# A change to a kernel

A Trainium2 kernel in raw Bass. Each change is traced through the code before it is run; then its result is given, and at the end why.

## The inputs

From the reference program:

~~~python
kernel_name = 'mk_conv_seq_d2_conv_nhwc256_r4_a34858'
~~~

The reference program's inputs, by name, type and shape:

~~~text
x: float32 [16, 16, 16, 64]
L0_conv_w_theta: float32 [64, 8]
L0_conv_w_phi: float32 [64, 8]
L0_conv_w_g: float32 [64, 32]
L0_conv_w_o: float32 [32, 64]
L0_conv_b_o: float32 [64]
L0_conv_sigma: float32 []
L1_conv_W_in: float32 [256, 64]
L1_conv_conv_w: float32 [128, 1, 4]
L1_conv_conv_b: float32 [128]
L1_conv_W_x: float32 [48, 128]
L1_conv_W_dt: float32 [128, 16]
L1_conv_b_dt: float32 [128]
L1_conv_A_log: float32 [128, 16]
L1_conv_Dp: float32 [128]
L1_conv_W_out: float32 [64, 128]
L1_conv_rms_w1: float32 [64]
L1_conv_rms_wf: float32 [64]
L1_conv_ln_w: float32 [64]
L1_conv_ln_b: float32 [64]
~~~

## The kernel

This version passes the check below. Parts that the changes do not touch are left out, as marked.

~~~python
import concourse.bass as bass
from concourse import mybir
from contextlib import ExitStack
F32 = mybir.dt.float32
BF16 = mybir.dt.bfloat16
ALU = mybir.AluOpType
ACT = mybir.ActivationFunctionType
AX = mybir.AxisListType
IMAGES, SIDE, C = 16, 16, 64
L = SIDE * SIDE
POOLED = L // 4
KEY, VAL = C // 8, C // 2
I = 2 * C
N = 16
R = 16
TAPS = 4
DIRS = 4
T = DIRS * L
HALF = T // 2
CHUNKS = L // 128
PADDED = L + 4
EPS = 1e-5
COPIES = 3
SPLIT_ROWS = 32 * COPIES
C_ROW = SPLIT_ROWS
A_RING, H_RING, C_RING = 4, 8, 4
LAG = 3
EXP_LN, SILU = "natural_log_exp_and_others", "silu_and_others"
THETA, PHI, G = 0, 32, 64
class Image:
    def __init__(self, pair, offset):
        self.pair, self.offset = pair, offset
        self.num = 2 * pair + offset
        self.buf = offset % 2
    def __add__(self, d):
        return Image(self.pair, self.offset + d)
def at_least(eng, sem, value):
    if not isinstance(value, int) or value > 0:
        eng.wait_ge(sem, value)
def all_at_least(eng, *waits):
    values = [v if isinstance(v, int) else eng.snap(eng.to_reg(v)) for _, v in waits]
    for (sem, _), value in zip(waits, values):
        at_least(eng, sem, value)
def build(nc, a, out):
    ctx = ExitStack()
    with ctx:
        def sb(name, shape, dt=F32):
            return ctx.enter_context(nc.sbuf_tensor(name, shape, dt))
        def ps(name, shape):
            return ctx.enter_context(nc.psum_tensor(name, shape, F32))
        def sem(name):
            return ctx.enter_context(nc.semaphore(name))
        ident = sb("ident", [128, 128])
# ... lines 54 to 61 left out
        w_conv = sb("w_conv", [128, 2, I])
# ... lines 63 to 66 left out
        diag_d = sb("diag_d", [I, I])
# ... lines 68 to 70 left out
        w_bc = sb("w_bc", [I, C_ROW + N])
# ... lines 72 to 97 left out
        x2 = [sb(f"x2_{q}", [128, L]) for q in range(2)]
# ... lines 99 to 102 left out
        xpad = sb("xpad", [128, DIRS, PADDED])
        u = [sb(f"u_{q}", [I, T]) for q in range(2)]
        gate = [sb(f"gate_{q}", [I, L]) for q in range(2)]
        x2l = [sb(f"x2l_{q}", [128, CHUNKS * C]) for q in range(2)]
# ... lines 107 to 139 left out
        ps_y = ps("ps_y", [128, T])
        ps_w = ps("ps_w", [128, T])
        w0, w1 = ps_w[:, 0:HALF], ps_w[:, HALF:T]
        c_dram = [nc.dram_tensor(f"c_dram_{q}", [N, T], F32, kind="Internal").ap() for q in range(2)]
# ... lines 144 to 168 left out
        padded = sem("padded")
        conv_done = sem("conv_done")
# ... lines 171 to 183 left out
        bc_mm = sem("bc_mm")
        hi_done = sem("hi_done")
        c_rows_done = sem("c_rows_done")
# ... lines 187 to 189 left out
        lo_done = sem("lo_done")
        c_stored = sem("c_stored")
        x2l_ps = sem("x2l_ps")
        x2l_done = sem("x2l_done")
# ... lines 194 to 202 left out
        hid_done = sem("hid_done")
# ... lines 204 to 226 left out
        def grid(view):
            return view.rearrange("p (h w) -> p h w", h=SIDE)
# ... lines 229 to 260 left out
        N_LOADS = len(loads) + len(gapped_loads)
        block = ctx.enter_context(nc.Block())
        def program(eng, setup, attend, project, steps, finish):
            setup()
            first = Image(0, 0)
            for part in attend(first):
                part()
            for part in project(first):
                part()
            for part in attend(first + 1):
                part()
            steps(first, None, first + 1, first + 2)
            steps(first + 1, first, first + 2, first + 3)
            with eng.Fori(0, (IMAGES - 4) // 2) as pair:
                for offset in (2, 3):
                    b = Image(pair, offset)
                    steps(b, b + -1, b + 1, b + 2)
            last = Image(0, IMAGES - 1)
            steps(last + -1, last + -2, last, None)
            steps(last, last + -1, None, None)
            for part in finish(last):
                part()
        @block.sync
        def _(sp):
            def setup():
                for dst, src in loads:
                    sp.dma_start(dst, src).then_inc(weights_in, 16)
                sp.wait_ge(gaps_zeroed, 2)
                for dst, src in gapped_loads:
                    sp.dma_start(dst, src).then_inc(weights_in, 16)
            def load_x(j):
                all_at_least(sp, (xb_done, j.num), (qkv_done, j.num))
                sp.wait_ge(weights_ready, 1)
                for half in range(2):
                    sp.dma_start(xt[C * half:C * half + C, :], a["x_t"][j.num, :, :]).then_inc(x_loaded, 16)
            def store_c(j):
                all_at_least(sp, (c_rows_done, j.num + 1), (products, N * (j.num - 1)))
                sp.dma_start(c_dram[j.buf], c_rows[C_ROW:C_ROW + N, :]).then_inc(c_stored, 16)
            def load_c(b, n):
                stored_c = [(c_stored, 16 * (b.num + 1))] if n == 0 else []
                all_at_least(sp, *stored_c, (products, N * b.num + n - C_RING + 1))
                sp.dma_start(c_all[n % C_RING][:, :], c_dram[b.buf][n, :].partition_broadcast(128)
                             ).then_inc(c_loaded[n % C_RING], 16)
            def store_out(j):
                sp.wait_ge(ofin_done, j.num + 1)
                sp.wait_ge(weights_ready, 1)
                sp.dma_start(out[j.num, :, :].rearrange("(k p) c -> p k c", p=128), ofin[:, :, :]
                             ).then_inc(stored, 16)
            def attend(j):
                return [lambda: load_x(j)]
            def project(j):
                return [lambda: store_c(j)]
            def finish(j):
                return [lambda: store_out(j)]
            def steps(b, done, coming, later):
                for n in range(N):
                    load_c(b, n)
                    if n == 8 and later:
                        load_x(later)
                    if n == 14 and coming:
                        store_c(coming)
                    if n == 15 and done:
                        store_out(done)
            program(sp, setup, attend, project, steps, finish)
            sp.wait_ge(stored, 16 * IMAGES)
        @block.tensor
        def _(pe):
            mm = nc.tensor.matmul
            def setup():
                pe.wait_ge(weights_in, 16 * N_LOADS)
                mm(w0[:, 0:I], w_x_dt[:, :], w_dt[:, :], start=True, stop=True).then_inc(step_w_done, 1)
                pe.wait_ge(weights_ready, 1)
            def qkv(j):
                pe.wait_ge(x_loaded, 32 * (j.num + 1))
                at_least(pe, lo_done, j.num)
                mm(w0[:, 0:L], w_qkv[:, :], xt[:, :], start=True, stop=True).then_inc(qkv_done, 1)
            def scores(j):
                pe.wait_ge(pooled_done, j.num + 1)
                for k in range(CHUNKS):
                    mm(w0[:, POOLED * k:POOLED * (k + 1)], theta[:, 128 * k:128 * (k + 1)], phi_p[:, :],
                       start=True, stop=True)
                mm(w0[0:POOLED, 2 * C:4 * C], g_p[:, :], w_o2[:, :], start=True, stop=True
                   ).then_inc(scores_done, 1)
            def attn_turn(j):
                pe.wait_ge(attn_done, j.num + 1)
                pe.wait_ge(gw_done, j.num + 1)
                for k in range(CHUNKS):
                    last = mm(w0[0:POOLED, 128 * k:128 * (k + 1)], attn[:, k, :], ident[:, :], start=True, stop=True)
                last.then_inc(attn_t_ps, 1)
            def attn_out(j):
                pe.wait_ge(attn_t_done, j.num + 1)
                pe.wait_ge(gw_done, j.num + 1)
                mm(w0[:, L:2 * L], gw[:, :], attn_t[:, :], start=True, stop=True).then_inc(o_done, 1)
            def x2_turn(j):
                pe.wait_ge(x2_done, j.num + 1)
                for k in range(CHUNKS):
                    last = mm(w0[:, L + C * k:L + C * (k + 1)], x2[j.buf][0:C, 128 * k:128 * (k + 1)], ident[0:C, 0:C],
                              start=True, stop=True)
                last.then_inc(x2l_ps, 1)
            def mean_square(j):
                pe.wait_ge(x2sq_done, j.num + 1)
                mm(w0[:, 0:L], mean_w[:, :], x2sq[:, :], start=True, stop=True).then_inc(ms_done, 1)
            def conv(j, half):
                pe.wait_ge(padded, 2 * DIRS * j.num + DIRS * (half + 1))
                if half == 0:
                    pe.wait_ge(x2l_done, j.num + 1)
                else:
                    at_least(pe, hid_done, j.num - 1)
                for tap2 in range(2):
                    mm(ps_w[:, HALF * half:HALF * (half + 1)], w_conv[:, tap2, :],
                       xpad[:, 2 * half:2 * half + 2, 2 * tap2:2 * tap2 + L],
                       start=(tap2 == 0), stop=(tap2 == 1)).then_inc(conv_done, 1)
            def gate_proj(j):
                pe.wait_ge(u_done, 2 * j.num + 1)
                mm(w0[:, 0:L], w_gate[:, :], xn[j.buf][:, :], start=True, stop=True).then_inc(gate_mm, 1)
            def step_proj(j):
                pe.wait_ge(gate_done, j.num + 1)
                pe.wait_ge(u_done, 2 * (j.num + 1))
                for half in range(2):
                    last = mm(ps_w[:, HALF * half:HALF * (half + 1)], w_step[:, :],
                              u[j.buf][:, HALF * half:HALF * (half + 1)], start=True, stop=True)
                last.then_inc(step_mm, 1)
            def bc_proj(j):
                pe.wait_ge(relx_done, j.num + 1)
                for half in range(2):
                    last = mm(ps_w[0:C_ROW + N, HALF * half:HALF * (half + 1)], w_bc[:, :],
                              u[j.buf][:, HALF * half:HALF * (half + 1)], start=True, stop=True)
                last.then_inc(bc_mm, 1)
            def b_rest(j, level):
                rows = 32 * (COPIES - level)
                pe.wait_ge(hi_done if level == 1 else mid_done, j.num + 1)
                for half in range(2):
                    last = mm(ps_w[0:rows, HALF * half:HALF * (half + 1)], neg_ident[0:SPLIT_ROWS, 0:rows],
                              b_parts[j.buf][:, HALF * half:HALF * (half + 1)], start=False, stop=True,
                              skip_group_check=True)
                last.then_inc(rest1_mm if level == 1 else rest2_mm, 1)
            def out_proj(j):
                pe.wait_ge(yg_done, DIRS * (j.num + 1))
                if j.offset < IMAGES - 1:
                    pe.wait_ge(lo_done, j.num + 2)
                at_least(pe, hid_done, j.num)
                for d in range(DIRS):
                    for k in range(CHUNKS):
                        m = CHUNKS * d + k
                        last = mm(w1[:, C * m:C * (m + 1)], yg[:, d, 128 * k:128 * (k + 1)], w_out[:, :],
                                  start=True, stop=True)
                last.then_inc(out_mm, 1)
            def spread_b(b, n):
                if n == 0:
                    pe.wait_ge(lo_done, b.num + 1)
                at_least(pe, scans, N * b.num + n - 1)
                for half in range(2):
                    last = mm(ps_b[n % 2][:, HALF * half:HALF * (half + 1)], pick_b[:, n, :],
                              b_parts[b.buf][:, HALF * half:HALF * (half + 1)], start=True, stop=True)
                last.then_inc(b_all_done, 1)
            def skip(b):
                for half in range(2):
                    mm(ps_y[:, HALF * half:HALF * (half + 1)], diag_d[:, :],
                       u[b.buf][:, HALF * half:HALF * (half + 1)], start=False, stop=False)
            def sum_state(b, n):
                pe.wait_ge(products, N * b.num + n + 1)
                if n == 0:
                    at_least(pe, yg_done, DIRS * b.num)
                for half in range(2):
                    last = mm(ps_y[:, HALF * half:HALF * (half + 1)], ident[:, :],
                              state[n % H_RING][:, HALF * half:HALF * (half + 1)],
                              start=(n == 0), stop=(n == N - 1))
                last.then_inc(sums, 1)
            def attend(j):
                return [lambda: qkv(j)]
            def project(j):
                return [lambda g=g: g(j) for g in (scores, attn_turn, attn_out, x2_turn, mean_square)] + [
                    lambda: conv(j, 0), lambda: conv(j, 1), lambda: gate_proj(j), lambda: step_proj(j),
                    lambda: bc_proj(j), lambda: b_rest(j, 1), lambda: b_rest(j, 2)]
            def finish(j):
                return [lambda n=n: sum_state(j, n) for n in range(N - LAG, N)] + [lambda: out_proj(j)]
            def steps(b, done, coming, later):
                spread_b(b, 0)
                for n in range(N):
                    if n < N - 1:
                        spread_b(b, n + 1)
                    if n > LAG:
                        sum_state(b, n - LAG)
                    elif n < LAG and done:
                        sum_state(done, N - LAG + n)
                    if n == 0 and coming:
                        scores(coming)
                    if n == 2 and coming:
                        attn_turn(coming)
                    if n == 3 and coming:
                        attn_out(coming)
                    if n == LAG:
                        sum_state(b, 0)
                    if n == 4 and done:
                        out_proj(done)
                    if n == 5 and coming:
                        x2_turn(coming)
                        mean_square(coming)
                    if n == 6:
                        skip(b)
                    if n in (7, 8) and coming:
                        conv(coming, n - 7)
                    if n == 9 and coming:
                        gate_proj(coming)
                    if n == 10 and coming:
                        step_proj(coming)
                    if n == 11 and coming:
                        bc_proj(coming)
                    if n == 13 and coming:
                        b_rest(coming, 1)
                    if n == 14 and coming:
                        b_rest(coming, 2)
                    if n == 15 and later:
                        qkv(later)
            program(pe, setup, attend, project, steps, finish)
        @block.scalar
        def _(act):
            f = nc.scalar.activation
            def setup():
                act.wait_ge(weights_in, 16 * N_LOADS)
                act.preload_act_table_set(EXP_LN)
                f(a_exp[:, :], a_log[:, :], ACT.Exp).then_inc(a_exp_done, 1)
                act.wait_ge(weights_ready, 1)
            def add_bias(j):
                act.wait_ge(x_loaded, 32 * (j.num + 1))
                at_least(act, x2_done, j.num)
                f(xb[:, :], xt[:, :], ACT.Identity, bias=sigma_b[:, :]).then_inc(xb_done, 1)
            def softmax_exp(j):
                act.wait_ge(nmax_done, j.num + 1)
                at_least(act, attn_done, j.num)
                for k in range(CHUNKS):
                    last = f(esc[:, k, :], w0[:, POOLED * k:POOLED * (k + 1)], ACT.Exp, bias=nmax[:, k:k + 1],
                             accum_out=esum[:, k:k + 1])
                last.then_inc(esc_done, 1)
            def attn_copy(j):
                act.wait_ge(attn_t_ps, j.num + 1)
                at_least(act, o_done, j.num)
                f(attn_t[:, :], w0[0:POOLED, 0:L], ACT.Copy).then_inc(attn_t_done, 1)
            def square(j):
                act.wait_ge(x2_done, j.num + 1)
                at_least(act, ms_done, j.num)
                f(x2sq[:, :], x2[j.buf][0:C, :], ACT.Square).then_inc(x2sq_done, 1)
            def rms_inverse(j):
                act.wait_ge(ms_done, j.num + 1)
                f(ln1[:, :], w0[:, 0:L], ACT.Ln, bias=eps[:, :]).then_inc(ln1_done, 1)
                at_least(act, xn_done, j.num)
                act.wait_ge(ln1_done, j.num + 1)
                f(rinv1[:, :], ln1[:, :], ACT.Exp, scale=-0.5).then_inc(rinv1_done, 1)
            def pad(j):
                act.wait_ge(xn_done, j.num + 1)
                at_least(act, conv_done, 4 * j.num)
                for d in range(DIRS):
                    f(grid(xpad[0:C, d, 3:3 + L]), ordered(xn[j.buf][0:C, :], d), ACT.Copy).then_inc(padded, 1)
                    f(grid(xpad[C:, d, 2:2 + L]), ordered(xn[j.buf][C:, :], d), ACT.Copy).then_inc(padded, 1)
            def conv_silu(j):
                act.preload_act_table_set(SILU)
                act.wait_ge(conv_done, 4 * j.num + 2)
                at_least(act, sums, N * (j.num - 1))
                at_least(act, du_done, j.num - 1)
                f(u[j.buf][:, 0:HALF], w0, ACT.Silu, bias=conv_b[:, :]).then_inc(u_done, 1)
                act.wait_ge(conv_done, 4 * (j.num + 1))
                f(u[j.buf][:, HALF:T], w1, ACT.Silu, bias=conv_b[:, :]).then_inc(u_done, 1)
            def gate_silu(j):
                act.wait_ge(gate_mm, j.num + 1)
                at_least(act, yg_done, DIRS * (j.num - 1))
                f(gate[j.buf][:, :], w0[:, 0:L], ACT.Silu).then_inc(gate_done, 1)
                act.preload_act_table_set(EXP_LN)
            def softplus_in(j):
                act.wait_ge(step_mm, j.num + 1)
                f(absx[:, :], ps_w[:, :], ACT.Abs, bias=b_dt[:, :]).then_inc(absx_done, 1)
                at_least(act, soft_done, j.num)
                f(relx[:, :], ps_w[:, :], ACT.Relu, bias=b_dt[:, :]).then_inc(relx_done, 1)
            def softplus_exp(j):
                act.wait_ge(absx_done, j.num + 1)
                at_least(act, rest_done, j.num)
                f(expx[:, :], absx[:, :], ACT.Exp, scale=-1.0).then_inc(expx_done, 1)
                act.wait_ge(expx_done, j.num + 1)
                f(onex[:, :], expx[:, :], ACT.Identity, bias=one[:, :]).then_inc(onex_done, 1)
            def softplus_ln(j):
                act.wait_ge(onex_done, j.num + 1)
                f(lnx[:, :], onex[:, :], ACT.Ln).then_inc(lnx_done, 1)
            def b_hi(j):
                act.wait_ge(bc_mm, j.num + 1)
                at_least(act, b_all_done, N * (j.num - 1))
                f(b_parts[j.buf][:, :], ps_w[0:SPLIT_ROWS, :], ACT.Copy).then_inc(hi_done, 1)
            def c_copy(j):
                act.wait_ge(bc_mm, j.num + 1)
                at_least(act, c_stored, 16 * j.num)
                f(c_rows[C_ROW:C_ROW + N, :], ps_w[C_ROW:C_ROW + N, :], ACT.Copy).then_inc(c_rows_done, 1)
            def b_mid(j):
                act.wait_ge(rest1_mm, j.num + 1)
                f(b_parts[j.buf][0:64, :], ps_w[0:64, :], ACT.Copy).then_inc(mid_done, 1)
            def b_lo(j):
                act.wait_ge(rest2_mm, j.num + 1)
                f(b_parts[j.buf][0:32, :], ps_w[0:32, :], ACT.Copy).then_inc(lo_done, 1)
            def decays(b, n):
                if n == 0:
                    act.wait_ge(step_done, b.num + 1)
                at_least(act, scans, N * b.num + n - A_RING + 1)
                f(decay[n % A_RING][:, :, 1:L], step[b.buf][:, :].rearrange("p (d t) -> p d t", d=DIRS)[:, :, 1:L],
                  ACT.Exp, scale=a_neg[:, n:n + 1]).then_inc(decay_done, 1)
            def hid_inverse(j):
                act.wait_ge(hid_done, j.num + 1)
                at_least(act, hln_done, j.num)
                for d in range(DIRS):
                    for k in range(CHUNKS):
                        m = CHUNKS * d + k
                        last = f(hidsq[:, m, :], hid[:, d, C * k:C * (k + 1)], ACT.Square, accum_out=hsum[:, m:m + 1])
                last.then_inc(hsum_done, 1)
                act.wait_ge(hsum_done, j.num + 1)
                f(hln[:, :], hsum[:, :], ACT.Ln, bias=eps[:, :], scale=1.0 / C).then_inc(hln_done, 1)
                act.wait_ge(hln_done, j.num + 1)
                at_least(act, hnorm_done, j.num)
                f(hinv[:, :], hln[:, :], ACT.Exp, scale=-0.5).then_inc(hinv_done, 1)
            def out_inverse(j):
                act.wait_ge(ovar_done, j.num + 1)
                f(oln[:, :], ovar[:, :], ACT.Ln, bias=eps[:, :], scale=1.0 / C).then_inc(oln_done, 1)
                act.wait_ge(oln_done, j.num + 1)
                at_least(act, onorm_done, j.num)
                f(oinv[:, :], oln[:, :], ACT.Exp, scale=-0.5).then_inc(oinv_done, 1)
            def attend(j):
                return []
            def project(j):
                return [lambda g=g: g(j) for g in (
                    add_bias, softmax_exp, attn_copy, square, rms_inverse, pad, conv_silu, gate_silu, softplus_in,
                    softplus_exp, b_hi, c_copy, softplus_ln, b_mid, b_lo)]
            def finish(j):
                return [lambda g=g: g(j) for g in (hid_inverse, out_inverse)]
            def steps(b, done, coming, later):
                for n in range(N):
                    decays(b, n)
                    if n == 3 and coming:
                        add_bias(coming)
                        softmax_exp(coming)
                    if n == 4 and coming:
                        attn_copy(coming)
                    if n == 6 and coming:
                        square(coming)
                    if n == 6 and done:
                        hid_inverse(done)
                    if n == 7 and coming:
                        rms_inverse(coming)
                    if n == 8 and coming:
                        pad(coming)
                    if n == 11 and coming:
                        conv_silu(coming)
                        gate_silu(coming)
                    if n == 12 and done:
                        out_inverse(done)
                    if n == 13 and coming:
                        softplus_in(coming)
                        softplus_exp(coming)
                        b_hi(coming)
                        softplus_ln(coming)
                    if n == 14 and coming:
                        c_copy(coming)
                        b_mid(coming)
                    if n == 15 and coming:
                        b_lo(coming)
            program(act, setup, attend, project, steps, finish)
        @block.gpsimd
        def _(pool):
            tt = nc.gpsimd.tensor_tensor
            def setup():
                nc.gpsimd.memset(w_bc[:, :], 0.0).then_inc(gaps_zeroed, 1)
                nc.gpsimd.memset(xpad[:, :, :], 0.0).then_inc(zeroed, 1)
                for r in range(A_RING):
                    nc.gpsimd.memset(decay[r][:, :, 0:1], 0.0).then_inc(zeroed, 1)
                pool.wait_ge(weights_ready, 1)
            def soft_sum(j):
                pool.wait_ge(lnx_done, j.num + 1)
                pool.wait_ge(relx_done, j.num + 1)
                at_least(pool, step_done, j.num)
                tt(soft[:, :], lnx[:, :], relx[:, :], ALU.add).then_inc(soft_done, 1)
            def soft_add(j):
                pool.wait_ge(soft_done, j.num + 1)
                pool.wait_ge(rest_done, j.num + 1)
                at_least(pool, decay_done, N * (j.num - 1))
                at_least(pool, du_done, j.num - 1)
                tt(step[j.buf][:, :], soft[:, :], lost[:, :], ALU.add).then_inc(step_done, 1)
            def product(b, n):
                pool.wait_ge(scans, N * b.num + n + 1)
                pool.wait_ge(c_loaded[n % C_RING], 16 * ((N // C_RING) * b.num + n // C_RING + 1))
                tt(state[n % H_RING][:, :], state[n % H_RING][:, :], c_all[n % C_RING][:, :], ALU.mult
                   ).then_inc(products, 1)
            def hid_norm(j):
                pool.wait_ge(hinv_done, j.num + 1)
                at_least(pool, osum_done, j.num)
                h8 = hid[:, :, :].rearrange("p d (k c) -> p (d k) c", c=C)
                tt(hnorm[:, :, :], h8, hinv[:, :].unsqueeze(2).broadcast_to([128, DIRS * CHUNKS, C]), ALU.mult
                   ).then_inc(hnorm_done, 1)
            def out_average(j):
                pool.wait_ge(osum_done, j.num + 1)
                at_least(pool, ocen_done, j.num)
                tt(oavg[:, :, :], osum[:, :, :], wf4_rows[:, :].unsqueeze(1).broadcast_to([128, CHUNKS, C]), ALU.mult
                   ).then_inc(oavg_done, 1)
            def out_square(j):
                pool.wait_ge(ocen_done, j.num + 1)
                at_least(pool, ovar_done, j.num)
                tt(osq[:, :, :], ocen[:, :, :], ocen[:, :, :], ALU.mult).then_inc(osq_done, 1)
# ... lines 661 to 671 left out
            def attend(j):
                return []
            def project(j):
                return [lambda g=g: g(j) for g in (soft_sum, soft_add)]
            def finish(j):
                return [lambda g=g: g(j) for g in (hid_norm, out_average, out_square, out_norm)]
            def steps(b, done, coming, later):
                for n in range(N):
                    product(b, n)
                    if n == 7 and done:
                        hid_norm(done)
                    if n == 8 and done:
                        out_average(done)
                    if n == 9 and done:
                        out_square(done)
                    if n == 11 and done:
                        out_norm(done)
                    if n == 12 and coming:
                        soft_sum(coming)
                    if n == 13 and coming:
                        soft_add(coming)
            program(pool, setup, attend, project, steps, finish)
        @block.vector
        def _(dve):
            v = nc.vector
            def setup():
                v.memset(mean_w[:, :], 1.0 / C).then_inc(zeroed, 1)
# ... lines 699 to 715 left out
                dve.wait_ge(zeroed, A_RING + 5)
                v.tensor_copy(w_step[:, :], w0[:, 0:I]).then_inc(weights_ready, 1)
                dve.wait_ge(weights_ready, 1)
            def pool2x2(dst, src):
# ... lines 720 to 722 left out
            def pooling(j):
                dve.wait_ge(qkv_done, j.num + 1)
                at_least(dve, scores_done, j.num)
                pool2x2(phi_p[:, :], w0[PHI:PHI + KEY, 0:L])
                pool2x2(g_p[:, :], w0[G:G + VAL, 0:L])
                v.tensor_copy(theta[:, :], w0[THETA:THETA + KEY, 0:L]).then_inc(pooled_done, 1)
            def row_max(j):
                dve.wait_ge(scores_done, j.num + 1)
                at_least(dve, o_done, j.num)
                v.tensor_copy(gw[:, :], w0[0:POOLED, 2 * C:4 * C]).then_inc(gw_done, 1)
                at_least(dve, esc_done, j.num)
                v.tensor_reduce(nmax[:, :], w0[:, 0:CHUNKS * POOLED].rearrange("p (k m) -> p k m", k=CHUNKS), AX.X,
                                ALU.max, negate=True).then_inc(nmax_done, 1)
            def attn_norm(j):
                dve.wait_ge(esc_done, j.num + 1)
                v.reciprocal(erec[:, :], esum[:, :]).then_inc(erec_done, 1)
                dve.wait_ge(erec_done, j.num + 1)
                at_least(dve, attn_t_ps, j.num)
                v.tensor_tensor(attn[:, :, :], esc[:, :, :], erec[:, :].unsqueeze(2).broadcast_to([128, CHUNKS, POOLED]),
                                ALU.mult).then_inc(attn_done, 1)
            def residual(j):
                dve.wait_ge(o_done, j.num + 1)
                dve.wait_ge(xb_done, j.num + 1)
                at_least(dve, x2l_ps, j.num - 1)
                v.scalar_tensor_tensor(x2[j.buf][:, :], w0[:, L:2 * L], sigma[:, :], xb[:, :], ALU.mult, ALU.add
                                       ).then_inc(x2_done, 1)
            def rms(j):
                dve.wait_ge(rinv1_done, j.num + 1)
                dve.wait_ge(x2_done, j.num + 1)
                at_least(dve, gate_mm, j.num - 1)
                at_least(dve, padded, 2 * DIRS * (j.num - 1))
                v.tensor_tensor(xn[j.buf][:, :], x2[j.buf][:, :], rinv1[:, :], ALU.mult).then_inc(xn_done, 1)
            def soft_rest(j):
                dve.wait_ge(onex_done, j.num + 1)
                at_least(dve, step_done, j.num)
                v.scalar_tensor_tensor(lost[:, :], onex[:, :], 1.0, expx[:, :], ALU.subtract, ALU.subtract, reverse1=True
                                       ).then_inc(rest_done, 1)
            def scan_weight(j):
                dve.wait_ge(step_done, j.num + 1)
                dve.wait_ge(u_done, 2 * (j.num + 1))
                at_least(dve, input_done, N * (j.num - 1))
                v.tensor_tensor(du[j.buf][:, :], step[j.buf][:, :], u[j.buf][:, :], ALU.mult).then_inc(du_done, 1)
            def x2_copy(j):
                dve.wait_ge(x2l_ps, j.num + 1)
                at_least(dve, hid_done, j.num - 1)
                v.tensor_copy(x2l[j.buf][:, :], w0[:, L:L + CHUNKS * C]).then_inc(x2l_done, 1)
            def scan(b, n):
                if n == 0:
                    dve.wait_ge(du_done, b.num + 1)
                dve.wait_ge(b_all_done, N * b.num + n + 1)
                v.tensor_tensor(ps_b[n % 2][:, :], du[b.buf][:, :], ps_b[n % 2][:, :], ALU.mult
                                ).then_inc(input_done, 1)
                dve.wait_ge(input_done, N * b.num + n + 1)
                dve.wait_ge(decay_done, N * b.num + n + 1)
                at_least(dve, sums, N * b.num + n - H_RING + 1)
                v.tensor_tensor_scan(state[n % H_RING][:, :], decay[n % A_RING][:, :, :].rearrange("p d t -> p (d t)"),
                                     ps_b[n % 2][:, :], 0.0, ALU.mult, ALU.add).then_inc(scans, 1)
            def gated(j):
                dve.wait_ge(sums, N * (j.num + 1))
                dve.wait_ge(gate_done, j.num + 1)
                at_least(dve, out_mm, j.num)
                for d in range(DIRS):
                    v.tensor_tensor(grid(yg[:, d, :]), ordered(ps_y[:, L * d:L * (d + 1)], d), grid(gate[j.buf][:, :]),
                                    ALU.mult).then_inc(yg_done, 1)
            def hidden(j):
                dve.wait_ge(out_mm, j.num + 1)
                dve.wait_ge(x2l_done, j.num + 1)
                at_least(dve, hnorm_done, j.num)
                v.tensor_tensor(hid[:, :, :], w1.rearrange("p (d x) -> p d x", d=DIRS),
                                x2l[j.buf][:, :].unsqueeze(1).broadcast_to([128, DIRS, CHUNKS * C]), ALU.add
                                ).then_inc(hid_done, 1)
            def dir_sum(j):
                dve.wait_ge(hnorm_done, j.num + 1)
                at_least(dve, oavg_done, j.num)
                v.tensor_reduce(osum[:, :, :].rearrange("p k c -> p (k c)"),
                                hnorm[:, :, :].rearrange("p (d k) c -> p (k c) d", d=DIRS), AX.X, ALU.add
                                ).then_inc(osum_done, 1)
            def centre(j):
                dve.wait_ge(oavg_done, j.num + 1)
                v.tensor_reduce(omean[:, :], oavg[:, :, :], AX.X, ALU.add).then_inc(omean_done, 1)
                dve.wait_ge(omean_done, j.num + 1)
                at_least(dve, onorm_done, j.num)
                v.scalar_tensor_tensor(ocen[:, :, :], omean[:, :].unsqueeze(2).broadcast_to([128, CHUNKS, C]), -1.0 / C,
                                       oavg[:, :, :], ALU.mult, ALU.add).then_inc(ocen_done, 1)
            def variance(j):
                dve.wait_ge(osq_done, j.num + 1)
                at_least(dve, oln_done, j.num)
                v.tensor_reduce(ovar[:, :], osq[:, :, :], AX.X, ALU.add).then_inc(ovar_done, 1)
            def attend(j):
                return []
            def project(j):
                return [lambda g=g: g(j) for g in (pooling, row_max, attn_norm, residual, rms, x2_copy, soft_rest,
                                                   scan_weight)]
            def finish(j):
                return [lambda g=g: g(j) for g in (gated, hidden, dir_sum, centre, variance)]
            def steps(b, done, coming, later):
                for n in range(N):
                    scan(b, n)
                    if n == 0 and coming:
                        pooling(coming)
                    if n == 1 and coming:
                        row_max(coming)
                    if n == 2 and coming:
                        attn_norm(coming)
                    if n == 3 and done:
                        gated(done)
                    if n == 4 and coming:
                        residual(coming)
                    if n == 5 and done:
                        hidden(done)
                    if n == 6 and coming:
                        rms(coming)
                        x2_copy(coming)
                    if n == 8 and done:
                        dir_sum(done)
                    if n == 9 and done:
                        centre(done)
                    if n == 10 and done:
                        variance(done)
                    if n == 13 and coming:
                        soft_rest(coming)
                    if n == 15 and coming:
                        scan_weight(coming)
            program(dve, setup, attend, project, steps, finish)
def kernel(x, L0_conv_w_theta, L0_conv_w_phi, L0_conv_w_g, L0_conv_w_o, L0_conv_b_o, L0_conv_sigma, L1_conv_W_in,
           L1_conv_conv_w, L1_conv_conv_b, L1_conv_W_x, L1_conv_W_dt, L1_conv_b_dt, L1_conv_A_log, L1_conv_Dp,
           L1_conv_W_out, L1_conv_rms_w1, L1_conv_rms_wf, L1_conv_ln_w, L1_conv_ln_b):
    import numpy as np
    import concourse.bacc as bacc
    from concourse.bass_utils import run_bass_kernel_spmd
    x = np.asarray(x)
    arrays = {
# ... lines 855 to 863 left out
        "onehot": np.tile(np.eye(32, N, dtype=np.float32), (COPIES, 1)),
# ... lines 865 to 867 left out
    aps = {name: nc.dram_tensor(f"in_{name}", v.shape, mybir.dt.from_np(v.dtype), kind="ExternalInput").ap()
           for name, v in arrays.items()}
    out = nc.dram_tensor("out", (IMAGES, L, C), F32, kind="ExternalOutput").ap()
# ... lines 871 to 874 left out
~~~

## The check

Each version is built for the chip and then run in the instruction-level simulator with its race detector on. The run must end, and the outputs must be finite and agree with the reference within bounds. A version can fail by a data race, a semaphore race, a deadlock, NaN or inf, wrong values, a read of memory that it has not written, or a refusal by the build. The simulator fills memory that was never written with NaN and refuses most reads of bytes that still belong to an earlier tile.

## Change 1, to the kernel above

~~~diff
--- before.py
+++ after.py
@@ -24,7 +24,9 @@
 SPLIT_ROWS = 32 * COPIES
 C_ROW = SPLIT_ROWS
 A_RING, H_RING, C_RING = 4, 8, 4
-LAG = 3
+SUM_BEFORE = {6: (1,), 8: (3,), 9: (4,), 13: (8, 9), 15: (12,)}
+SUM_AFTER = {2: (0,), 6: (2,), 9: (5,), 10: (6,), 11: (7,), 13: (10,), 14: (11,)}
+SUM_NEXT = {0: (13,), 1: (14, 15)}
 EXP_LN, SILU = "natural_log_exp_and_others", "silu_and_others"
 THETA, PHI, G = 0, 32, 64
 class Image:
@@ -317,7 +319,7 @@
                     load_c(b, n)
                     if n == 8 and later:
                         load_x(later)
-                    if n == 14 and coming:
+                    if n == 15 and coming:
                         store_c(coming)
                     if n == 15 and done:
                         store_out(done)
@@ -332,7 +334,7 @@
                 pe.wait_ge(weights_ready, 1)
             def qkv(j):
                 pe.wait_ge(x_loaded, 32 * (j.num + 1))
-                at_least(pe, lo_done, j.num)
+                at_least(pe, c_rows_done, j.num)
                 mm(w0[:, 0:L], w_qkv[:, :], xt[:, :], start=True, stop=True).then_inc(qkv_done, 1)
             def scores(j):
                 pe.wait_ge(pooled_done, j.num + 1)
@@ -360,16 +362,16 @@
             def mean_square(j):
                 pe.wait_ge(x2sq_done, j.num + 1)
                 mm(w0[:, 0:L], mean_w[:, :], x2sq[:, :], start=True, stop=True).then_inc(ms_done, 1)
-            def conv(j, half):
-                pe.wait_ge(padded, 2 * DIRS * j.num + DIRS * (half + 1))
-                if half == 0:
-                    pe.wait_ge(x2l_done, j.num + 1)
-                else:
-                    at_least(pe, hid_done, j.num - 1)
-                for tap2 in range(2):
-                    mm(ps_w[:, HALF * half:HALF * (half + 1)], w_conv[:, tap2, :],
-                       xpad[:, 2 * half:2 * half + 2, 2 * tap2:2 * tap2 + L],
-                       start=(tap2 == 0), stop=(tap2 == 1)).then_inc(conv_done, 1)
+            def conv(j, half, tap2):
+                if tap2 == 0:
+                    pe.wait_ge(padded, 2 * DIRS * j.num + DIRS * (half + 1))
+                    if half == 0:
+                        pe.wait_ge(x2l_done, j.num + 1)
+                    else:
+                        at_least(pe, hid_done, j.num - 1)
+                mm(ps_w[:, HALF * half:HALF * (half + 1)], w_conv[:, tap2, :],
+                   xpad[:, 2 * half:2 * half + 2, 2 * tap2:2 * tap2 + L],
+                   start=(tap2 == 0), stop=(tap2 == 1)).then_inc(conv_done, 1)
             def gate_proj(j):
                 pe.wait_ge(u_done, 2 * j.num + 1)
                 mm(w0[:, 0:L], w_gate[:, :], xn[j.buf][:, :], start=True, stop=True).then_inc(gate_mm, 1)
@@ -380,12 +382,10 @@
                     last = mm(ps_w[:, HALF * half:HALF * (half + 1)], w_step[:, :],
                               u[j.buf][:, HALF * half:HALF * (half + 1)], start=True, stop=True)
                 last.then_inc(step_mm, 1)
-            def bc_proj(j):
+            def bc_proj(j, half):
                 pe.wait_ge(relx_done, j.num + 1)
-                for half in range(2):
-                    last = mm(ps_w[0:C_ROW + N, HALF * half:HALF * (half + 1)], w_bc[:, :],
-                              u[j.buf][:, HALF * half:HALF * (half + 1)], start=True, stop=True)
-                last.then_inc(bc_mm, 1)
+                mm(ps_w[0:C_ROW + N, HALF * half:HALF * (half + 1)], w_bc[:, :],
+                   u[j.buf][:, HALF * half:HALF * (half + 1)], start=True, stop=True).then_inc(bc_mm, 1)
             def b_rest(j, level):
                 rows = 32 * (COPIES - level)
                 pe.wait_ge(hi_done if level == 1 else mid_done, j.num + 1)
@@ -397,7 +397,7 @@
             def out_proj(j):
                 pe.wait_ge(yg_done, DIRS * (j.num + 1))
                 if j.offset < IMAGES - 1:
-                    pe.wait_ge(lo_done, j.num + 2)
+                    pe.wait_ge(c_rows_done, j.num + 2)
                 at_least(pe, hid_done, j.num)
                 for d in range(DIRS):
                     for k in range(CHUNKS):
@@ -413,10 +413,9 @@
                     last = mm(ps_b[n % 2][:, HALF * half:HALF * (half + 1)], pick_b[:, n, :],
                               b_parts[b.buf][:, HALF * half:HALF * (half + 1)], start=True, stop=True)
                 last.then_inc(b_all_done, 1)
-            def skip(b):
-                for half in range(2):
-                    mm(ps_y[:, HALF * half:HALF * (half + 1)], diag_d[:, :],
-                       u[b.buf][:, HALF * half:HALF * (half + 1)], start=False, stop=False)
+            def skip(b, half):
+                mm(ps_y[:, HALF * half:HALF * (half + 1)], diag_d[:, :],
+                   u[b.buf][:, HALF * half:HALF * (half + 1)], start=False, stop=False)
             def sum_state(b, n):
                 pe.wait_ge(products, N * b.num + n + 1)
                 if n == 0:
@@ -427,51 +426,63 @@
                               start=(n == 0), stop=(n == N - 1))
                 last.then_inc(sums, 1)
             def attend(j):
-                return [lambda: qkv(j)]
+                parts = [lambda g=g: g(j) for g in (qkv, scores, attn_turn, attn_out)]
+                return parts if j.offset == 0 else [lambda: spread_b(j + -1, 0)] + parts
             def project(j):
-                return [lambda g=g: g(j) for g in (scores, attn_turn, attn_out, x2_turn, mean_square)] + [
-                    lambda: conv(j, 0), lambda: conv(j, 1), lambda: gate_proj(j), lambda: step_proj(j),
-                    lambda: bc_proj(j), lambda: b_rest(j, 1), lambda: b_rest(j, 2)]
+                return [lambda: x2_turn(j), lambda: mean_square(j),
+                        lambda: conv(j, 0, 0), lambda: conv(j, 0, 1), lambda: conv(j, 1, 0), lambda: conv(j, 1, 1),
+                        lambda: gate_proj(j), lambda: step_proj(j), lambda: bc_proj(j, 0), lambda: bc_proj(j, 1),
+                        lambda: b_rest(j, 1), lambda: b_rest(j, 2)]
             def finish(j):
-                return [lambda n=n: sum_state(j, n) for n in range(N - LAG, N)] + [lambda: out_proj(j)]
+                return [lambda k=k: sum_state(j, k) for n in (0, 1) for k in SUM_NEXT[n]] + [lambda: out_proj(j)]
             def steps(b, done, coming, later):
-                spread_b(b, 0)
                 for n in range(N):
+                    if done:
+                        for k in SUM_NEXT.get(n, ()):
+                            sum_state(done, k)
+                    for k in SUM_BEFORE.get(n, ()):
+                        sum_state(b, k)
+                    if n == 0 and coming:
+                        x2_turn(coming)
+                        mean_square(coming)
+                    if n == 1 and coming:
+                        conv(coming, 0, 0)
+                    if n == 2 and done:
+                        out_proj(done)
+                    if n == 3 and coming:
+                        conv(coming, 0, 1)
+                    if n == 4 and coming:
+                        conv(coming, 1, 0)
+                    if n == 5 and coming:
+                        gate_proj(coming)
+                    if n == 6 and coming:
+                        step_proj(coming)
+                    if n in (8, 9) and coming:
+                        bc_proj(coming, n - 8)
+                    if n == 11 and coming:
+                        b_rest(coming, 2)
+                    if n == 13 and later:
+                        scores(later)
                     if n < N - 1:
                         spread_b(b, n + 1)
-                    if n > LAG:
-                        sum_state(b, n - LAG)
-                    elif n < LAG and done:
-                        sum_state(done, N - LAG + n)
-                    if n == 0 and coming:
-                        scores(coming)
-                    if n == 2 and coming:
-                        attn_turn(coming)
-                    if n == 3 and coming:
-                        attn_out(coming)
-                    if n == LAG:
-                        sum_state(b, 0)
-                    if n == 4 and done:
-                        out_proj(done)
-                    if n == 5 and coming:
-                        x2_turn(coming)
-                        mean_square(coming)
-                    if n == 6:
-                        skip(b)
-                    if n in (7, 8) and coming:
-                        conv(coming, n - 7)
+                    for k in SUM_AFTER.get(n, ()):
+                        sum_state(b, k)
+                    if n == 4 and coming:
+                        conv(coming, 1, 1)
+                    if n == 4:
+                        skip(b, 0)
                     if n == 9 and coming:
-                        gate_proj(coming)
-                    if n == 10 and coming:
-                        step_proj(coming)
-                    if n == 11 and coming:
-                        bc_proj(coming)
-                    if n == 13 and coming:
                         b_rest(coming, 1)
-                    if n == 14 and coming:
-                        b_rest(coming, 2)
+                    if n == 12 and later:
+                        qkv(later)
+                    if n == 13:
+                        skip(b, 1)
+                    if n == 14 and later:
+                        attn_turn(later)
                     if n == 15 and later:
-                        qkv(later)
+                        attn_out(later)
+                    if n == 15 and coming:
+                        spread_b(coming, 0)
             program(pe, setup, attend, project, steps, finish)
         @block.scalar
         def _(act):
@@ -540,11 +551,11 @@
                 act.wait_ge(onex_done, j.num + 1)
                 f(lnx[:, :], onex[:, :], ACT.Ln).then_inc(lnx_done, 1)
             def b_hi(j):
-                act.wait_ge(bc_mm, j.num + 1)
+                act.wait_ge(bc_mm, 2 * (j.num + 1))
                 at_least(act, b_all_done, N * (j.num - 1))
                 f(b_parts[j.buf][:, :], ps_w[0:SPLIT_ROWS, :], ACT.Copy).then_inc(hi_done, 1)
             def c_copy(j):
-                act.wait_ge(bc_mm, j.num + 1)
+                act.wait_ge(bc_mm, 2 * (j.num + 1))
                 at_least(act, c_stored, 16 * j.num)
                 f(c_rows[C_ROW:C_ROW + N, :], ps_w[C_ROW:C_ROW + N, :], ACT.Copy).then_inc(c_rows_done, 1)
             def b_mid(j):
@@ -583,40 +594,40 @@
             def project(j):
                 return [lambda g=g: g(j) for g in (
                     add_bias, softmax_exp, attn_copy, square, rms_inverse, pad, conv_silu, gate_silu, softplus_in,
-                    softplus_exp, b_hi, c_copy, softplus_ln, b_mid, b_lo)]
+                    softplus_exp, b_hi, softplus_ln, b_mid, b_lo, c_copy)]
             def finish(j):
                 return [lambda g=g: g(j) for g in (hid_inverse, out_inverse)]
             def steps(b, done, coming, later):
                 for n in range(N):
                     decays(b, n)
-                    if n == 3 and coming:
+                    if n == 1 and coming:
                         add_bias(coming)
                         softmax_exp(coming)
-                    if n == 4 and coming:
+                    if n == 2 and coming:
                         attn_copy(coming)
-                    if n == 6 and coming:
                         square(coming)
+                        rms_inverse(coming)
+                    if n == 3 and coming:
+                        pad(coming)
                     if n == 6 and done:
                         hid_inverse(done)
-                    if n == 7 and coming:
-                        rms_inverse(coming)
-                    if n == 8 and coming:
-                        pad(coming)
-                    if n == 11 and coming:
+                    if n == 6 and coming:
                         conv_silu(coming)
                         gate_silu(coming)
-                    if n == 12 and done:
-                        out_inverse(done)
-                    if n == 13 and coming:
+                    if n == 7 and coming:
                         softplus_in(coming)
+                    if n == 8 and coming:
                         softplus_exp(coming)
+                    if n == 11 and coming:
                         b_hi(coming)
                         softplus_ln(coming)
+                    if n == 13 and coming:
+                        b_mid(coming)
                     if n == 14 and coming:
+                        b_lo(coming)
                         c_copy(coming)
-                        b_mid(coming)
-                    if n == 15 and coming:
-                        b_lo(coming)
+                    if n == 15 and done:
+                        out_inverse(done)
             program(act, setup, attend, project, steps, finish)
         @block.gpsimd
         def _(pool):
@@ -678,18 +689,18 @@
             def steps(b, done, coming, later):
                 for n in range(N):
                     product(b, n)
-                    if n == 7 and done:
+                    if n == 2 and done:
                         hid_norm(done)
-                    if n == 8 and done:
+                    if n == 4 and done:
                         out_average(done)
-                    if n == 9 and done:
+                    if n == 9 and coming:
+                        soft_sum(coming)
+                    if n == 10 and done:
                         out_square(done)
-                    if n == 11 and done:
+                    if n == 10 and coming:
+                        soft_add(coming)
+                    if n == 13 and done:
                         out_norm(done)
-                    if n == 12 and coming:
-                        soft_sum(coming)
-                    if n == 13 and coming:
-                        soft_add(coming)
             program(pool, setup, attend, project, steps, finish)
         @block.vector
         def _(dve):
@@ -809,9 +820,9 @@
                 at_least(dve, oln_done, j.num)
                 v.tensor_reduce(ovar[:, :], osq[:, :, :], AX.X, ALU.add).then_inc(ovar_done, 1)
             def attend(j):
-                return []
+                return [lambda g=g: g(j) for g in (pooling, row_max, attn_norm, residual)]
             def project(j):
-                return [lambda g=g: g(j) for g in (pooling, row_max, attn_norm, residual, rms, x2_copy, soft_rest,
+                return [lambda g=g: g(j) for g in (rms, x2_copy, soft_rest,
                                                    scan_weight)]
             def finish(j):
                 return [lambda g=g: g(j) for g in (gated, hidden, dir_sum, centre, variance)]
@@ -819,30 +830,30 @@
                 for n in range(N):
                     scan(b, n)
                     if n == 0 and coming:
-                        pooling(coming)
-                    if n == 1 and coming:
-                        row_max(coming)
-                    if n == 2 and coming:
-                        attn_norm(coming)
-                    if n == 3 and done:
-                        gated(done)
-                    if n == 4 and coming:
-                        residual(coming)
-                    if n == 5 and done:
-                        hidden(done)
-                    if n == 6 and coming:
                         rms(coming)
                         x2_copy(coming)
-                    if n == 8 and done:
+                    if n == 1 and done:
+                        gated(done)
+                    if n == 2 and done:
+                        hidden(done)
+                    if n == 5 and done:
                         dir_sum(done)
-                    if n == 9 and done:
+                    if n == 10 and done:
                         centre(done)
-                    if n == 10 and done:
+                    if n == 11 and coming:
+                        soft_rest(coming)
+                    if n == 12 and done:
                         variance(done)
-                    if n == 13 and coming:
-                        soft_rest(coming)
-                    if n == 15 and coming:
+                    if n == 12 and later:
+                        pooling(later)
+                    if n == 13 and later:
+                        row_max(later)
+                    if n == 14 and later:
+                        attn_norm(later)
+                    if n == 14 and coming:
                         scan_weight(coming)
+                    if n == 15 and later:
+                        residual(later)
             program(dve, setup, attend, project, steps, finish)
 def kernel(x, L0_conv_w_theta, L0_conv_w_phi, L0_conv_w_g, L0_conv_w_o, L0_conv_b_o, L0_conv_sigma, L1_conv_W_in,
            L1_conv_conv_w, L1_conv_conv_b, L1_conv_W_x, L1_conv_W_dt, L1_conv_b_dt, L1_conv_A_log, L1_conv_Dp,
~~~

### Trace

**Step 1. The hunks in order.**
- Constants: `LAG` gives way to `SUM_BEFORE`, `SUM_AFTER` and `SUM_NEXT`, which schedule `sum_state` (`ps_y`, `sums`).
- SP: `store_c(coming)` moves from n=14 to n=15 (`c_dram`, `c_stored`).
- PE `qkv` and `out_proj`: the guard on `ps_w` becomes `c_rows_done` in place of `lo_done`.
- PE `conv`, `bc_proj` and `skip` are split; `bc_mm` now counts 2 per image.
- PE `attend`, `project`, `finish` and `steps`: `qkv` to `attn_out` run for `later` at n=12..15. `x2_turn` and `mean_square` run for `coming` at n=0. `out_proj(done)` is at n=2, and `spread_b(coming, 0)` at n=15.
- ACT: the `bc_mm` waits double, `c_copy` goes after `b_lo`, and parts move earlier.
- Pool: `hid_norm` n=2, `out_average` n=4, `soft_sum` n=9, `out_square` and `soft_add` n=10, `out_norm` n=13.
- DVE: `pooling` to `residual` run for `later`. `rms` and `x2_copy` are at n=0, `gated` n=1, `hidden` n=2, `dir_sum` n=5, `centre` n=10, `soft_rest` n=11, `variance` n=12.

**Step 2. Is every sum issued once and in order?**
Walking n gives 0 (after n=2), 1 and 2 (n=6), 3 (n=8), 4 and 5 (n=9), 6, 7, 8, 9, 10, 11, 12 (before n=15), then 13 at next n=0 and 14, 15 at next n=1. That is all 16, ascending. `skip(b, 0)` at n=4 and `skip(b, 1)` at n=13 fall after the `start=True` of sum 0 and before the `stop` of sum 15. The scan needs `sums >= N*b + n - 7`: scan 8 needs 1 (PE n=6), scan 13 needs 6 (n=9), scan 15 needs 8 (n=11). No spread that these sums need sits behind them.

**Step 3. Does `c_rows_done` protect `ps_w`?**
ACT now issues `b_mid`, `b_lo`, `c_copy`; the Trainium skill gives ScalarE a strict FIFO queue. `c_copy` is the last reader of both banks, with `b_lo` in front of it. `qkv(later)` in steps(0) has j.num=2 and waits `c_rows_done >= 2`, which is `c_copy(1)`. `out_proj(done)` with done=0 also waits for 2. During steps(1) n=2 that value is reached already by `c_copy(1)` in steps(0). The last reader is covered.

**Step 4. Split counters.**
`bc_mm` rises by one per half, and `b_hi` and `c_copy` wait `2 * (j.num + 1)`: 2 for image 0, 4 for image 1. `conv_done` still rises four per image, and its thresholds 4j+2 and 4(j+1) match the order (0,0), (0,1), (1,0), (1,1). `w1` is guarded at tap 0 by `hid_done`. These agree.

**Step 5. Prologue.**
PE runs `qkv(0)` to `attn_out(0)`, project(0), `spread_b(0,0)`, then `qkv(1)` to `attn_out(1)`. `attn_turn(1)` needs `softmax_exp(1)`, which ACT issues in steps(0) at n=1. `decays(0,0)`, `(0,1)` and `(0,2)` have no positive scan threshold, so ACT reaches it and `attn_copy(1)`. DVE then finishes `residual(1)` and enters steps(0). `spread_b` for n=0 is issued exactly once per image.

**Step 6. Steps(0), b=0, done=None, coming=1, later=2.**
DVE n=0: `scan(0,0)`, then `rms(1)`, which waits for `rinv1_done` 2. ACT n=2 gives it after `mean_square(1)` at PE n=0. `x2_copy(1)` has `at_least(dve, hid_done, 0)`, which emits no wait.
At the tail, DVE n=14 `attn_norm(2)` waits for `esc_done` 3. ACT issues `softmax_exp(2)` in steps(1) n=1, after `decays(1,1)`, which needs `scans >= 14`; scan(0,13) is already issued. `attn_copy(2)` follows `decays(1,2)`, needing 15 scans, and scan(0,14) precedes `attn_norm(2)`. PE n=14 issues `spread_b(0,15)` before `attn_turn(2)`. The ring of waits around `later` is open.
PE n=9 `b_rest(1,1)` needs `b_hi` at ACT n=11, where `decays(0,11)` needs 8 scans; spreads up to 10 are out. PE n=11 needs `b_mid` at ACT n=13, with 10 scans, also available. PE n=12 needs `c_copy` at ACT n=14, with 11 scans, available. Steps(0) completes.

**Step 7. Steps(1), b=1, done=0, coming=2, later=3, on DVE.**
The order at the head is now: n=0 `scan(1,0)`, `rms(2)`, `x2_copy(2)`; n=1 `scan(1,1)`, `gated(0)`; n=2 `scan(1,2)`, `hidden(0)`.
`x2_copy` is unchanged: `dve.wait_ge(x2l_ps, j.num + 1)`, then `at_least(dve, hid_done, j.num - 1)`. For j.num=2 the second wait is `hid_done >= 1`.
Who increments `hid_done`? Only `hidden`, by one per image. `hidden(0)` is reached from `steps` with `if n == 2 and done`; in steps(0) done was None, and DVE `finish` comes at the very end. So at this point `hid_done` is 0.
Could another engine supply it? No printed line outside `hidden` increments that name. The needed `hidden(0)` sits behind `x2_copy(2)` in the same DVE instruction stream, and VectorE is strict FIFO by the Trainium skill. The wait can never be met.
Earlier code had `hidden(done)` at n=5 and `x2_copy(coming)` at n=6, so `hid_done` was 1 by then. The wait is also a real need: `hidden(0)` reads `x2l[0]`, which `x2_copy(2)` overwrites.

**Step 8. Do the other engines get stuck with it?**
PE n=1 `conv(2, 0, 0)` waits `x2l_done >= 3`, given by the blocked copy. ACT and Pool soon run out of scans and products: `decays(1,4)` needs `scans >= 17`, met by scan(1,0), while `decays(1,5)` needs 18, which never comes. Everything halts.

**Step 9. Could a race show first?**
Remaining handovers in steps(0): `conv(1,1,*)` writes `w1` while ACT or DVE may read `w0`, a different bank. `x2_copy` follows `rms`, whose wait on `rinv1_done` puts it after the Ln read of `w0`. `store_c(1)` waits for `products >= 0` and `c_rows_done` 2. Pool's moved parts concern done=None here. `attn_out(2)` writes `w0[:, L:2L]` after `attn_t_done`. No unordered pair appears.

**Step 10. Not decided here.**
`setup`, `pool2x2`, `ordered` and `out_norm` are partly or wholly left out; none can increment `hid_done` for image 0 between n=0 and n=2 of DVE steps(1), given the printed call order.

**Step 11. Weighing.**
One fault was found and it holds on every schedule: DVE waits in `x2_copy(2)` for an increment that it issues itself two steps later. It arises in the second image's steps, before the runtime loop. The forecast is a deadlock.

Verdict before the run: it deadlocks (chance of passing: 2 in 100).

### Result

The version deadlocked.

~~~text
DeadlockException: Deadlock detected!
simulate(): machine quiescent with 28 timeline(s) still parked — deadlock:
  core 0 I-143: parked on SemWait { wait: SyncWait { sync_type: semaphore, id: 158, ant_name: Some("products"), wait_mode: sem_ge_imm, wait_value: Some(18), wait_reg: None }, receive_overhead_ns: 0 }
  core 0 I-1755: parked on SemWait { wait: SyncWait { sync_type: semaphore, id: 153, ant_name: Some("scans"), wait_mode: sem_ge_imm, wait_value: Some(18), wait_reg: None }, receive_overhead_ns: 8 }
  core 0 I-2416: parked on SemWait { wait: SyncWait { sync_type: semaphore, id: 153, ant_name: Some("scans"), wait_mode: sem_ge_imm, wait_value: Some(18), wait_reg: None }, receive_overhead_ns: 8 }
  core 0 I-3102: parked on SemWait { wait: SyncWait { sync_type: semaphore, id: 162, ant_name: Some("hid_done"), wait_mode: sem_ge_imm, wait_value: Some(1), wait_reg: None }, receive_overhead_ns: 7 }
[cut]
~~~

## Trying a fix

Step 7 found it: I-3102, parked on `hid_done` for 1, is `x2_copy(2)` ahead of `hidden(0)` on DVE. A repair can put the copy after `hidden`, and PE's `conv(coming, 0, 0)`, which needs `x2l_done`, after `out_proj(done)`, which feeds `hidden`. The message is cut.

~~~diff
--- before.py
+++ after.py
@@ -446,8 +446,8 @@
                         x2_turn(coming)
                         mean_square(coming)
-                    if n == 1 and coming:
-                        conv(coming, 0, 0)
                     if n == 2 and done:
                         out_proj(done)
+                    if n == 2 and coming:
+                        conv(coming, 0, 0)
                     if n == 3 and coming:
                         conv(coming, 0, 1)
@@ -832,9 +832,10 @@
                     if n == 0 and coming:
                         rms(coming)
-                        x2_copy(coming)
                     if n == 1 and done:
                         gated(done)
                     if n == 2 and done:
                         hidden(done)
+                    if n == 2 and coming:
+                        x2_copy(coming)
                     if n == 5 and done:
                         dir_sum(done)
~~~

The order becomes `gated(0)`, `out_proj(0)`, `hidden(0)`, `x2_copy(2)`, `conv(2, 0, 0)`, with spread 2 already issued at PE n=1. `pad(2)` at ACT n=3 needs only 16 scans. No count or space changes, and `w0` has no new writer before the copy. The risk is a second fault hidden by the deadlock, perhaps in `out_norm`, which is left out; the later waits of steps(1) look satisfiable, so passing is likely. Chance of passing: 87 in 100.

The patched version passed the check.

The pass confirms both moves together; neither was run alone, and the patched version was not run on a chip. The patch cures the fault: every wait stays, and the `hid_done` need of `x2_copy` is met earlier in the stream. It gives up part of the change: tap 0 of `conv(coming, 0, ...)` leaves n=1 and now stands behind `out_proj(done)` and `hidden(done)`. Naming `out_norm` as a risk was a guess at left-out lines.

## Why change 1 failed

The deciding rule comes from the code: one stream cannot pass a wait that its own later instruction satisfies. The wait itself is real and stays. In the passing kernel `hidden(done)` at n == 5 preceded `x2_copy(coming)` at n == 6, and PE issued `out_proj(done)` at n == 4, before `conv(coming, 0)` at n == 7. A chip would hang too.

The trace in hindsight. The forecast was right, and step 7 decided it.

Step 2 has one false place: "scan 8 needs 1 (PE n=6)". One completed sum is `sum_state(b, 0)`, which `SUM_AFTER` issues at n == 2. The finding does not rest on it. Step 9 is false where it says that Pool's moved parts concern done=None: `soft_sum(coming)` and `soft_add(coming)` moved too, to n == 9 and n == 10, and both run for image 1 in steps(0). The forecast does not rest on that either, and the patched version, which keeps those places, passed.

Step 8 names the PE wait on `x2l_done` but does not follow it to `out_proj(0)` behind it, the second cycle that the patched version also had to open. That steps(0) completes, as step 6 holds, is supported by the parked values 18 of the next image and by the pass of the patched version. Step 10 sets the left-out lines aside.

To carry over. When work is moved earlier in a software-pipelined schedule, check for each moved wait, and for each wait on moved work, that the increment it needs is not issued later in the same engine's stream. Then check that no other engine's wait on the moved work stands ahead of what that increment needs.
